# A change to a kernel

A Trainium2 kernel in raw Bass. Each change is traced through the code before it is run; then its result is given, and at the end why.

## The inputs

From the reference program:

~~~python
kernel_name = 'mk_adaln_d1_jaxref_r4_bd0e4c'
~~~

The reference program's inputs, by name, type and shape:

~~~text
L0_attn_hidden_states: float32 [4, 1024, 256]
L0_attn_Wq: float32 [256, 256]
L0_attn_Wk: float32 [256, 256]
L0_attn_Wv: float32 [256, 256]
L0_attn_Wg: float32 [256, 256]
L0_attn_Wo: float32 [256, 256]
L0_attn_lepe_w: float32 [256, 1, 5]
L0_attn_lepe_b: float32 [256]
L0_ffn_router_weight: float32 [32, 256]
L0_ffn_e_score_bias: float32 [32]
L0_ffn_gate_up_proj: float32 [32, 256, 256]
L0_ffn_down_proj: float32 [32, 256, 128]
L0_ffn_shared_gate_w: float32 [256, 256]
L0_ffn_shared_up_w: float32 [256, 256]
L0_ffn_shared_down_w: float32 [256, 256]
L0_c: float32 [4, 256]
L0_wmod: float32 [256, 1536]
~~~

## The kernel

This version passes the check below. Parts that the changes do not touch are left out, as marked.

~~~python
from contextlib import ExitStack
import numpy as np
import concourse.bass as bass
from concourse import mybir
F32 = mybir.dt.float32
I32 = mybir.dt.int32
U32 = mybir.dt.uint32
ALU = mybir.AluOpType
ACT = mybir.ActivationFunctionType
AX_X = mybir.AxisListType.X
PE, DVE = mybir.EngineType.PE, mybir.EngineType.DVE
P = 128
B, S, D = 4, 1024, 256
H, DK = 8, 32
HW = DK // 2
C = D // P
HC = H // C
VW = P + 2
TILES = S // P
HALF = 512
HALVES = S // HALF
TPH = HALF // P
PAIRS = TILES // 2
T = B * S
NT = T // P
TAPS = 5
PAD = TAPS // 2
E, I, TOPK = 32, 128, 6
WCOLS = C * 2 * I + D
DOWN = C * 2 * I
MOD = 6 * D
EPS = 1e-5
GATE_MIN = 0.25
NORM_MIN = 1e-12
SENTINEL, MARK = -3e38, -2e38
RSQRT_SEED = float(0x5F3759DF)
ROW = D + E + 1
REGION = T + P
BLOCKS = T * TOPK // P + E
SUMS = 3
OUT_ROWS = T + P
BUF = 8
SUM_OF = [u % SUMS for u in range(BUF)]
ADDS = [SUM_OF.count(i) for i in range(SUMS)]
NTH_ADD = [SUM_OF[:u].count(SUM_OF[u]) for u in range(BUF)]
ROUNDS = BLOCKS // BUF
LAPS = 2
UNROLL = LAPS * BUF
PART = TPH
PARTS = NT // PART
ORDER = [0, 1, PARTS - 2, PARTS - 1] + list(range(2, PARTS - 2))
BEFORE = 7
LINKS = 58
def adaln_block_kernel(nc, x, w_q, w_k, w_v, w_g, w_o, lepe_w, lepe_b, w_router, e_bias, w_experts,
                       w_sg, w_su, w_sd, c_t, w_mod, rope_dim, consts, rank_consts, out):
    ctx = ExitStack()
    with ctx:
        def sb(name, shape, dt=F32):
            return ctx.enter_context(nc.sbuf_tensor(name, shape, dt))
        def psum(name, shape):
            return ctx.enter_context(nc.psum_tensor(name, shape, F32))
        def sem(name):
            return ctx.enter_context(nc.semaphore(name))
        rows = nc.dram_tensor("expert_rows", ((E + 1) * REGION, ROW), F32, kind="Internal").ap()
        h2_cols = nc.dram_tensor("h2_cols", (PARTS - 2, P, C, HALF), F32, kind="Internal").ap()
        sums = [nc.dram_tensor(f"expert_sums{i}", (OUT_ROWS, D), F32, kind="Internal").ap() for i in range(SUMS)]
        ps_narrow = psum("ps_narrow", [P, 2, 512])
        ps_wide = psum("ps_wide", [P, 2, 2, 512])
        ps_kv = psum("ps_kv", [P, C, 512])
# ... lines 70 to 72 left out
        ident = cst[:, 0:P]
# ... lines 74 to 78 left out
        before = rcst[:, 0:P]
        ones = rcst[:, P:2 * P]
        base1 = rcst[:, 2 * P:2 * P + E]
        tok0 = rcst[:, 2 * P + E:2 * P + E + TILES]
        block_no = rcst[0:E, 2 * P + E + TILES:2 * P + E + TILES + BLOCKS]
        pad_no = rcst[:, 2 * P + E + TILES + BLOCKS:2 * P + E + TILES + BLOCKS + 1]
        pad_row = sb("pad_row", [P, ROW])
        seen = sb("seen", [P, TILES + 1, E])
        ecol = sb("ecol", [E, 4])
        ecol_i = sb("ecol_i", [E, 2], I32)
        after_blk = sb("after_blk", [E, BLOCKS])
        tab_f = sb("tab_f", [1, 3, BLOCKS])
        table = sb("table", [1, 2, BLOCKS], I32)
        pad_f = sb("pad_f", [1, E])
        pad_at = sb("pad_at", [1, E], I32)
        ARENA = 37500
        arena = sb("arena", [P, ARENA])
        at = [0]
        def take(*shape, overlay=None, rows_=P):
            n = int(np.prod(shape))
            o = at[0] if overlay is None else overlay
            if overlay is None:
                at[0] += n
            assert o + n <= ARENA, (o, n)
            v = arena[0:rows_, o:o + n]
            if len(shape) == 2:
                v = v.rearrange("p (a b) -> p a b", a=shape[0])
            if len(shape) == 3:
                v = v.rearrange("p (a b c) -> p a b c", a=shape[0], b=shape[1])
            return v
        wall = take(E, WCOLS)
        wall_end = at[0]
        at[0] = 0
        fin = [[take(PART, D) for _ in range(SUMS)] for _ in range(PARTS)]
        assert at[0] <= wall_end
        at[0] = 0
        wq = take(C, D)
# ... lines 116 to 122 left out
        EARLY = at[0] // WCOLS
# ... lines 124 to 151 left out
        at[0] = max(at[0], wall_end)
# ... lines 153 to 155 left out
        yb = take(BUF, D, overlay=h2t_at)
        h2_at = at[0]
        h2 = take(TILES, D)
        wgu = take(4, DOWN, overlay=h2_at)
        hrow_at = at[0]
        hrow = take(TILES, ROW)
        xb = take(BUF, ROW, overlay=hrow_at)
# ... lines 163 to 172 left out
        rs_y = take(TILES)
        rs_t = take(TILES)
        mx = take(TILES)
        logit = take(TILES, E)
        prob = take(TILES, E)
        psm = take(TILES)
        score = take(TILES, E + 2)
        left = take(TILES, E + 2)
        top8 = take(TILES, 8)
        comb = take(TILES, E)
        mask = take(TILES, E)
        slot8 = take(TILES, 8)
        tok = take(TILES)
        routing_end, at[0] = at[0], routing_at
        xbt = take(2, C * P)
        hsil = take(2, P)
        hmid = take(2, P)
        at[0] = max(at[0], routing_end)
        wsg = take(C, D)
        wsu = take(C, D)
        wsd = take(C, D)
# ... lines 194 to 197 left out
        LATE = -(-C * HALF // WCOLS)
        mid = [own, take(C, HALF, overlay=(E - LATE) * WCOLS)] + (at_rows + [own]) * 2
        slot_i = sb("slot_i", [P, TILES, 8], U32)
        spare_v, spare_a, spare_p = sb("spare_v", [P, 1]), sb("spare_a", [P, 4]), sb("spare_p", [P, 2])
        s_zero = sem("s_sums_zeroed")
        s_held, s_spare = sem("s_gpsimd_held"), sem("s_spare_zeroed")
        dest = sb("dest", [P, BUF], U32)
        s_w_mod, s_w_proj, s_w = sem("s_modulation_in"), sem("s_projections_in"), sem("s_weights_in")
# ... lines 206 to 209 left out
        s_wall = sem("s_experts_in")
# ... lines 211 to 215 left out
        s_pad_row = sem("s_pad_row")
# ... lines 217 to 248 left out
        s_table = sem("s_table")
        s_xb = [sem(f"s_block_in{i}") for i in range(BUF)]
        s_xbt, s_xbc = sem("s_block_transposed"), sem("s_block_copied")
        s_wgu = sem("s_block_weights_copied")
        s_gu, s_hs, s_hm = sem("s_gate_up"), sem("s_silu"), sem("s_mid")
        s_y, s_yc = sem("s_down"), sem("s_down_weighted")
        s_dest = sem("s_dest")
        s_put = [sem(f"s_added_to_sum{i}") for i in range(SUMS)]
        s_fin = [sem(f"s_outputs_in{i}") for i in range(PARTS)]
        s_pair, s_res = sem("s_pair_added"), sem("s_result")
        block = ctx.enter_context(nc.Block())
        x_v = x.rearrange("b (t p) d -> b p t d", p=P)
        out_v = out.rearrange("b (t p) d -> p (b t) d", p=P)
        GATES = 2 * D
        MOD_LOADS = [(ct, c_t), (wmod[:, :, 0:GATES], w_mod[:, :, 0:GATES])]
        PROJ_LOADS = [(cst[:], consts), (wq, w_q), (wk, w_k), (rdim, rope_dim), (wv, w_v), (wg, w_g),
                      (wmod[:, :, GATES:], w_mod[:, :, GATES:])]
        LOADS = [(rcst[:], rank_consts), (wo, w_o), (lw, lepe_w), (lb, lepe_b), (wr, w_router), (ebias, e_bias)]
        SHARED_LOADS = [(wsg, w_sg), (wsu, w_su), (wsd, w_sd)]
        WAIT_MOD, WAIT_PROJ, WAIT_W = 16 * len(MOD_LOADS), 16 * len(PROJ_LOADS), 16 * len(LOADS)
        def rounds(engine, body):
            body(0, True, False, True)
            with engine.Fori(1, B - 1) as b:
                body(b, True, True, True)
            body(B - 1, True, True, False)
            body(B, False, True, False)
        def expert_of(engine, j):
            return nc.values_load(table[0:1, 0, bass.ds(j, 1)], engines=(engine,), min_val=0, max_val=E - 1,
                                  skip_runtime_bounds_check_because="the table's experts are kept under E when it is made")
        @block.sync
        def _(sp):
# ... lines 280 to 290 left out
            def keep_h2(b):
                sp.wait_ge(s_h2t, (b + 1) * PAIRS)
                for hf in range(HALVES):
                    sp.dma_start(h2_cols[b * HALVES + hf], h2t[:, :, hf * HALF:(hf + 1) * HALF]).then_inc(s_stored, 16)
            for i in range(SUMS):
                sp.dma_start(sums[i].rearrange("(t p) d -> p t d", p=P),
                             pad_row[:, None, 0:D].to_broadcast([P, OUT_ROWS // P, D])).then_inc(s_zero, 16)
            for dst, src in SHARED_LOADS:
                sp.dma_start(dst, src).then_inc(s_shared_in, 16)
            def load_h2(i):
                sp.dma_start(shared_in[i], h2_cols[ORDER[i]]).then_inc(s_h2p[i], 16)
# ... lines 302 to 329 left out
            def load_blocks(g, first_round):
                for u in range(BUF):
                    j = g * BUF + u
                    at_row = sp.value_load(table[0:1, 1, bass.ds(j, 1)], min_val=0, max_val=E * REGION)
                    if not first_round:
                        sp.wait_ge(s_yc, j - BUF + 1)
                    sp.dma_start(xb[:, u, :], rows[bass.ds(at_row, P), :]).then_inc(s_xb[u], 16)
            load_blocks(0, True)
            sp.wait_ge(s_su, 6)
            load_h2(7)
            with sp.Fori(1, ROUNDS) as g:
                load_blocks(g, False)
            for i in range(SUMS):
                sp.wait_ge(s_put[i], 16 * ADDS[i] * ROUNDS)
            sp.wait_ge(s_y, BLOCKS)
            for n in range(PARTS):
                first = ORDER[n] * PART * P
                for k in range(SUMS):
                    sp.dma_start(fin[n][k], sums[k][first:first + PART * P, :].rearrange(
                        "(t p) d -> p t d", p=P)).then_inc(s_fin[n], 16)
        @block.gpsimd
        def _(pool):
            def hold(n):
                pool.wait_ge(s_held, n + 1)
                nc.gpsimd.tensor_tensor(spare_p[:, 0:1], spare_p[:, 1:2], spare_p[:, 1:2], ALU.add).then_inc(s_held, 1)
            nc.gpsimd.memset(spare_p[:], 0.0).then_inc(s_held, 1)
            with pool.Fori(0, B) as b:
                pool.wait_ge(s_slot, b + 2)
                pool.wait_ge(s_hrow, b + 2)
                hold(2 * b)
                for t in range(TILES):
                    for k in range(TOPK):
                        nc.gpsimd.indirect_dma_start(rows, bass.IndirectOffsetOnAxis(ap=slot_i[:, t, k:k + 1], axis=0),
                                                     hrow[:, t, :], None, bounds_check=E * REGION - 1,
                                                     oob_is_err=True).then_inc(s_scat, 16)
                pool.wait_ge(s_scat, (b + 1) * (16 * TILES * TOPK))
                hold(2 * b + 1)
            pool.wait_ge(s_zero, 16 * SUMS)
            def add_blocks(g, first_round):
                for u in range(BUF):
                    j = g * BUF + u
                    pool.wait_ge(s_dest, j + 1)
                    pool.wait_ge(s_yc, j + 1)
                    to = SUM_OF[u]
                    if not (first_round and NTH_ADD[u] == 0):
                        pool.wait_ge(s_put[to], 16 * ADDS[to] * g + 16 * NTH_ADD[u])
                    hold(j + 2 * B)
                    nc.gpsimd.indirect_dma_start(sums[to], bass.IndirectOffsetOnAxis(ap=dest[:, u:u + 1], axis=0),
                                                 yb[:, u, :], None, bounds_check=OUT_ROWS - 1, oob_is_err=True,
                                                 compute_op=ALU.add).then_inc(s_put[to], 16)
            add_blocks(0, True)
            with pool.Fori(1, ROUNDS) as g:
                add_blocks(g, False)
            for n in range(PARTS):
                pool.wait_ge(s_fin[n], 16 * SUMS)
                nc.gpsimd.tensor_tensor(fin[n][1], fin[n][1], fin[n][2], ALU.add).then_inc(s_pair, 1)
        @block.scalar
        def _(act):
            act.wait_ge(s_spare, 1)
            act.wait_ge(s_w_mod, WAIT_MOD)
            nc.scalar.activation(sc, ct, ACT.Silu).then_inc(s_cond, 1)
            def alone(n):
                nc.scalar.copy(spare_a[:, n:n + 1], spare_a[:, 3:4])
# ... lines 393 to 408 left out
            def shared_silu(i):
                act.wait_ge(s_sg, i + 1)
                if i == 2:
                    act.wait_ge(s_hrow, B + 1)
                if i >= 4:
                    act.wait_ge(s_sd, i - 3 if i > 4 else 1)
                nc.scalar.activation(mid[i], ps_wide[:, 0], ACT.Silu).then_inc(s_sgs, 1)
# ... lines 416 to 418 left out
                def copy_h1(b, p):
                    act.wait_ge(s_tr, b * PAIRS + p + 1)
                    for c in range(C):
                        last = nc.scalar.activation(h1t[:, c, p * 2 * P:(p + 1) * 2 * P],
                                                    ps_narrow[:, p % 2, c * 2 * P:(c + 1) * 2 * P], ACT.Identity,
                                                    bias=mod_bcol[:, c:c + 1], scale=mod_bcol[:, C + c:C + c + 1])
                    last.then_inc(s_h1, 1)
                def copy_kv(p):
                    act.wait_ge(s_kvt, b * PAIRS + p + 1)
                    nc.scalar.copy(k_sb[:, 2 * p:2 * p + 2, :], ps_wide[:, p % 2, 0].rearrange("p (t d) -> p t d", d=D))
                    nc.scalar.copy(v_sb[:, 2 * p:2 * p + 2, :, 0:P],
                                   ps_wide[:, p % 2, 1].rearrange("p (t c n) -> p t c n", c=C, n=P)).then_inc(s_kvc, 1)
                def copy_vt(hf, slot):
                    act.wait_ge(s_vp, b * HALVES + hf + 1)
                    for c in range(C):
                        last = nc.scalar.activation(vt[:, c, PAD + hf * HALF:PAD + (hf + 1) * HALF], ps_wide[:, slot, c],
                                                    ACT.Identity, accum_out=vsum_h[:, c, hf:hf + 1])
                    last.then_inc(s_vt, 1)
                def copy_g(hf, slot):
                    act.wait_ge(s_gp, b * HALVES + hf + 1)
                    nc.scalar.copy(gt[:, :, hf * HALF:(hf + 1) * HALF], ps_wide[:, slot]).then_inc(s_g, 1)
# ... lines 440 to 470 left out
                def copy_rows():
                    act.wait_ge(s_held, 2 * b - 1)
                    nc.scalar.copy(hrow[:, :, 0:D], h2).then_inc(s_hrow, 1)
                def exponentials():
                    act.wait_ge(s_lgm, b)
                    nc.scalar.activation(prob, logit, ACT.Exp).then_inc(s_exp, 1)
# ... lines 477 to 505 left out
            def copy_block(j, u, early):
                act.wait_ge(s_xbt, j + 1)
                if not early:
                    act.wait_ge(s_gu, j - 1)
                nc.scalar.copy(xbt[:, u % 2, :], ps_narrow[:, u % 2, 0:C * P]).then_inc(s_xbc, 1)
            def silu(j, u, early):
                act.wait_ge(s_gu, j + 1)
                if not early:
                    act.wait_ge(s_hm, j - 1)
                nc.scalar.activation(hsil[:, u % 2, :], ps_wide[:, 0, u % 2, 0:P], ACT.Silu).then_inc(s_hs, 1)
            def steps(g, first, last):
                for u in range(UNROLL):
                    j = g * UNROLL + u
                    if not (last and u == UNROLL - 1):
                        copy_block(j + 1, u + 1, first and u == 0)
                    silu(j, u, first and u < 2)
            G = BLOCKS // UNROLL
            copy_block(0, 0, True)
            steps(0, True, False)
            with act.Fori(1, G - 1) as g:
                steps(g, False, False)
            steps(G - 1, False, True)
            def put_out(n):
                act.wait_ge(s_res, n + 1)
                tiles = slice(ORDER[n] * PART, (ORDER[n] + 1) * PART)
                act.dma_start(out_v[:, tiles, :], x2[:, tiles, :]).then_inc(s_out, 16)
# ... lines 532 to 537 left out
        def _(pe):
# ... lines 539 to 547 left out
            def mod_rows(b):
                if b:
                    pe.wait_ge(s_mod_row, b)
                else:
                    pe.wait_ge(s_cond_spread, 1)
                for n in range(2):
                    for c in range(C):
                        last = mm(ps_kv[:, n], sc_b[:, c * B + b, :], wmod[:, c, GATES + n * HALF:GATES + (n + 1) * HALF],
                                  start=(c == 0), stop=(c == C - 1))
                last.then_inc(s_mod_sums, 1)
            def shared(w, i, slot, done):
                for m in range(C):
                    for c in range(C):
                        last = mm(ps_wide[:, slot, m], w[:, c, m * P:(m + 1) * P], shared_in[i][:, c, :],
                                  start=(c == 0), stop=(c == C - 1))
                last.then_inc(done, 1)
            def shared_gate(i):
                if i not in (2, 3):
                    pe.wait_ge(s_h2p[i], 16)
                if i:
                    pe.wait_ge(s_sgs, i)
                else:
                    pe.wait_ge(s_shared_in, 16 * len(SHARED_LOADS))
                    pe.wait_ge(s_x2, B * HALVES - 1)
                shared(wsg, i, 0, s_sg)
            def shared_up(i):
                if i:
                    pe.wait_ge(s_sm, i)
                else:
                    pe.wait_ge(s_x2, B * HALVES)
                shared(wsu, i, 1, s_su)
# ... lines 579 to 588 left out
                def turn(src, ready, done, first, p):
                    pe.wait_ge(ready, first + p + 1)
                    for i in range(2):
                        for c in range(C):
                            last = nc.tensor.transpose(ps_narrow[:, p % 2, c * 2 * P + i * P:c * 2 * P + (i + 1) * P],
                                                       src[:, 2 * p + i, c * P:(c + 1) * P], ident)
                    last.then_inc(done, 1)
# ... lines 596 to 604 left out
                def project(w, rhs, hf, slot, done):
                    for m in range(C):
                        for c in range(C):
                            last = mm(ps_wide[:, slot, m], w[:, c, m * P:(m + 1) * P], rhs[:, c, hf * HALF:(hf + 1) * HALF],
                                      start=(c == 0), stop=(c == C - 1))
                    last.then_inc(done, 1)
                def project_out(hf):
                    for i in range(TPH):
                        t = hf * TPH + i
                        for c in range(C):
                            last = mm(ps_wide[:, hf, i // 2, (i % 2) * D:(i % 2 + 1) * D], num[:, hf, c, i * P:(i + 1) * P],
                                      wo_g[:, c, :], start=(c == 0), stop=(c == C - 1))
                    last.then_inc(s_wo, 1)
                def rank():
                    pe.wait_ge(s_mask, b)
                    mm(ps_narrow[:, 1, 0:TILES * E], before, mask, start=True, stop=False)
                    mm(ps_narrow[:, 1, 0:TILES * E], ones, seen[:, 0:TILES, :], start=False, stop=True).then_inc(s_rank, 1)
# ... lines 622 to 712 left out
                    def numerators(hf):
                        for m in range(C):
                            last = mm(ps_kv[:, m] if hf else ps_wide[:, 1, m], kvm[:, m, :],
                                      qt[:, m, hf * HALF:(hf + 1) * HALF], start=True, stop=True)
                        last.then_inc(s_num, 1)
                    def broadcast(hf):
                        for m in range(C):
                            last = mm(ps_wide[:, hf, m], head_rows[:, m * P:(m + 1) * P],
                                      rden_x[:, hf * TPH:(hf + 1) * TPH, :], start=True, stop=True)
                        last.then_inc(s_rdb, 1)
# ... lines 723 to 737 left out
                def turn_next(p):
                    if p == 1 and back:
                        pe.wait_ge(s_taken, b + 1)
                    if p >= 2:
                        pe.wait_ge(s_h1, (b + 1) * PAIRS + p - 1)
                    turn(xhat, s_xhat, s_tr, (b + 1) * PAIRS, p)
# ... lines 744 to 773 left out
            def turn_block(j, n, u, early):
                pe.wait_ge(s_xb[u], (n + 1) * 16)
                if not early:
                    pe.wait_ge(s_xbc, j - 1)
                for c in range(C):
                    last = nc.tensor.transpose(ps_narrow[:, u % 2, c * P:(c + 1) * P], xb[:, u, c * P:(c + 1) * P], ident)
                last.then_inc(s_xbt, 1)
            def gate_up(j, u, early):
                pe.wait_ge(s_xbc, j + 1)
                pe.wait_ge(s_wgu, j + 1)
                if not early:
                    pe.wait_ge(s_hm, j - 1)
                for half in range(2):
                    for c in range(C):
                        first = c * 2 * I + half * I
                        last = mm(ps_wide[:, 0, u % 2, half * P:(half + 1) * P], wgu[:, u % 4, first:first + I],
                                  xbt[:, u % 2, c * P:(c + 1) * P], start=(c == 0), stop=(c == C - 1))
                last.then_inc(s_gu, 1)
            def down(j, e, u, early):
                pe.wait_ge(s_hm, j + 1)
                if not early:
                    pe.wait_ge(s_yc, j - 1)
                mm(ps_wide[:, 1, u % 2, 0:D], hmid[:, u % 2, :], wall[:, bass.ds(e, 1), DOWN:DOWN + D],
                   start=True, stop=True).then_inc(s_y, 1)
            def steps(g, first, last):
                for u in range(UNROLL):
                    j = g * UNROLL + u
                    if not (last and u == UNROLL - 1):
                        turn_block(j + 1, g * LAPS + (u + 1) // BUF, (u + 1) % BUF, first and u == 0)
                    gate_up(j, u, first and u < 2)
                    if not (first and u < 1):
                        down(j - 1, expert_of(PE, j - 1), (u - 1) % BUF, first and u < 3)
            G = BLOCKS // UNROLL
            turn_block(0, 0, 0, True)
            steps(0, True, False)
            with pe.Fori(1, G - 1) as g:
                steps(g, False, False)
            steps(G - 1, False, True)
            down(BLOCKS - 1, expert_of(PE, BLOCKS - 1), BUF - 1, False)
            pe.wait_ge(s_yc, BLOCKS)
            shared_gate(BEFORE)
            shared_up(BEFORE)
# ... lines 816 to 822 left out
        def _(dve):
            v = nc.vector
            linked = [0, 0]
            def link(ins):
                ins.then_inc(s_link, 1)
                linked[1] += 1
                dve.wait_ge(s_link, linked[0] + linked[1])
            def alone():
                v.memset(spare_v[:], 0.0)
# ... lines 832 to 839 left out
            def first_norm(b):
                for t in range(TILES):
                    last = v.tensor_scalar(xhat[:, t:t + 1, :], x2[:, bass.ds(b * TILES + t, 1), :], neg_mean[0][:, t:t + 1],
                                           rs_y[:, t:t + 1], ALU.add, ALU.mult)
                    if t % 2:
                        last.then_inc(s_xhat, 1)
                v.tensor_copy(mod_bcol[:, :, None], mod_col[:, :, bass.ds(b, 1)]).then_inc(s_bcol, 1)
            v.memset(spare_a[:], 0.0).then_inc(s_spare, 1)
            link(v.memset(pad_row[:], 0.0))
            v.memset(seen[:, 0, :], 0.0)
            v.memset(score[:, :, E:E + 2], SENTINEL).then_inc(s_slot, 1)
            v.memset(rden, 0.0).then_inc(s_taken, 1)
            v.memset(vt[:, :, 0:PAD], 0.0)
            v.memset(vt[:, :, PAD + S:PAD + S + PAD], 0.0)
# ... lines 854 to 860 left out
                                 1.0, None, ALU.add))
            first_norm(0)
            dve.wait_ge(s_w, WAIT_W)
            v.tensor_copy(pad_row[:, D + E:ROW], pad_no).then_inc(s_pad_row, 1)
            v.tensor_copy(tok, tok0)
            dve.wait_ge(s_w_proj, WAIT_PROJ)
            def mod_rows(b):
                dve.wait_ge(s_mod_sums, b + 2)
                for i in (0, 3):
                    src = ps_kv[:, i // 2, (i % 2) * D:(i % 2 + 1) * D]
                    size, sign = gate_tmp[:, 0, :], gate_tmp[:, 1, :]
                    link(v.tensor_copy(sign, src))
                    link(v.scalar_tensor_tensor(size, sign, -1.0, sign, ALU.mult, ALU.max))
                    v.tensor_scalar(size, size, GATE_MIN, None, ALU.max)
                    link(v.tensor_scalar(sign, sign, 0.0, 2.0, ALU.is_ge, ALU.mult))
                    link(v.scalar_tensor_tensor(mod_row[:, b, i, :], sign, -1.0, size, ALU.add, ALU.mult))
                v.tensor_copy(mod_row[:, b, 1, :], ps_kv[:, 0, D:2 * D])
                v.tensor_scalar(mod_row[:, b, 2, :], ps_kv[:, 1, 0:D], 1.0, None, ALU.add).then_inc(s_mod_row, 1)
            def gate_of(n):
                return mod_row[:, n * PART // TILES, 3:4, :].to_broadcast([P, PART, D])
            def shared_mid(i):
                dve.wait_ge(s_sgs, i + 1)
                dve.wait_ge(s_su, i + 1)
                v.tensor_tensor(mid[i], mid[i], ps_wide[:, 1], ALU.mult).then_inc(s_sm, 1)
            def shared_add(i):
                dve.wait_ge(s_sd, i + 1)
                by_tile = ps_kv[:].rearrange("p a (t d) -> p (a t) d", d=D)
                part = x2[:, ORDER[i] * PART:(ORDER[i] + 1) * PART, :]
                link(v.tensor_tensor(by_tile, by_tile, gate_of(ORDER[i]), ALU.mult))
                v.tensor_tensor(part, part, by_tile, ALU.add).then_inc(s_sx, 1)
            def body(b, front, back, follows):
# ... lines 892 to 913 left out
                def add_o(hf):
                    dve.wait_ge(s_wo, b * HALVES + hf + 1)
                    part = x2[:, bass.ds(b * TILES + hf * TPH, TPH), :]
                    v.tensor_tensor(part, part, ps_wide[:, hf].rearrange("p a (t d) -> p (a t) d", d=D), ALU.add).then_inc(s_x2, 1)
                def softmax():
                    dve.wait_ge(s_lg, b)
                    lg = ps_narrow[:, 0, 0:TILES * E].rearrange("p (t e) -> p t e", e=E)
                    link(v.tensor_reduce(mx, lg, AX_X, ALU.max))
                    v.tensor_tensor(logit, lg, mx[:, :, None].to_broadcast(wide), ALU.subtract).then_inc(s_lgm, 1)
# ... lines 923 to 943 left out
                def take_ranks():
                    dve.wait_ge(s_rank, b)
                    v.tensor_tensor(comb, ps_narrow[:, 1, 0:TILES * E].rearrange("p (t e) -> p t e", e=E),
                                    base1[:, None, :].to_broadcast(wide), ALU.add).then_inc(s_taken, 1)
                    dve.wait_ge(s_taken, b + 1)
                    link(v.tensor_tensor(comb, comb, mask, ALU.mult))
                def slots():
# ... lines 951 to 958 left out
                    link(v.tensor_scalar(psm, psm, NORM_MIN, None, ALU.max))
                    link(v.reciprocal(psm, psm))
                    v.tensor_tensor(hrow[:, :, D:D + E], comb, psm[:, :, None].to_broadcast(wide), ALU.mult)
                    link(v.tensor_copy(hrow[:, :, D + E:ROW], tok[:, :, None]))
                    v.tensor_scalar(tok, tok, float(S), None, ALU.add).then_inc(s_slot, 1)
                def center():
                    for t in range(TILES):
                        last = v.scalar_tensor_tensor(h2[:, t:t + 1, :], x2[:, bass.ds(a * TILES + t, 1), :],
                                                      neg_mean[1][:, t:t + 1], mod_row[:, bass.ds(a, 1), 2, :], ALU.add, ALU.mult)
                    link(last)
                def modulate():
                    for t in range(TILES):
                        last = v.scalar_tensor_tensor(h2[:, t:t + 1, :], h2[:, t:t + 1, :], rs_y[:, t:t + 1],
                                                      mod_row[:, bass.ds(a, 1), 1, :], ALU.mult, ALU.add)
                        if t % 2:
                            last.then_inc(s_h2, 1)
# ... lines 975 to 1014 left out
                def norm_next():
                    inverse_roots(0, b + 1)
                    dve.wait_ge(s_qk, b * 4 + 4)
                    first_norm(b + 1)
# ... lines 1019 to 1095 left out
            link(v.scalar_tensor_tensor(tab_f[:, 2, :], f_e, float(REGION), tab_f[:, 1, :], ALU.mult, ALU.add))
            v.tensor_scalar(table[:, 1, :], tab_f[:, 2, :], float(E * REGION), None, ALU.min).then_inc(s_table, 1)
            dve.wait_ge(s_table, 2)
            def places(j, n, u):
                dve.wait_ge(s_xb[u], (n + 1) * 16)
                if not (isinstance(n, int) and n == 0):
                    to = SUM_OF[u]
                    dve.wait_ge(s_put[to], 16 * ADDS[to] * (n - 1) + 16 * (NTH_ADD[u] + 1))
                v.tensor_copy(dest[:, u:u + 1], xb[:, u, D + E:ROW]).then_inc(s_dest, 1)
            def copy_weights(j, e, u, early):
                if not early:
                    dve.wait_ge(s_gu, j - 3)
                v.tensor_copy(wgu[:, u % 4:u % 4 + 1, :], wall[:, bass.ds(e, 1), 0:DOWN]).then_inc(s_wgu, 1)
            def middle(j, u, early):
                dve.wait_ge(s_hs, j + 1)
                if not early:
                    dve.wait_ge(s_y, j - 1)
                v.tensor_tensor(hmid[:, u % 2, :], hsil[:, u % 2, :], ps_wide[:, 0, u % 2, P:2 * P], ALU.mult).then_inc(s_hm, 1)
            def weigh(j, e, u):
                dve.wait_ge(s_y, j + 1)
                v.tensor_scalar(yb[:, u, :], ps_wide[:, 1, u % 2, 0:D], xb[:, u, bass.ds(e + D, 1)], None,
                                ALU.mult).then_inc(s_yc, 1)
            def steps(g, first, last):
                expert = {}
                for u in range(UNROLL):
                    j = g * UNROLL + u
                    if not (last and u >= UNROLL - 2):
                        expert[u + 2] = expert_of(DVE, j + 2)
                        copy_weights(j + 2, expert[u + 2], u + 2, first and u < 2)
                    middle(j, u % BUF, first and u < 2)
                    if u < 3 and not (first and u < 1) and u - 1 not in expert:
                        expert[u - 1] = expert_of(DVE, j - 1)
                    if not (first and u < 1):
                        weigh(j - 1, expert[u - 1], (u - 1) % BUF)
                    if not (last and u == UNROLL - 1):
                        places(j + 1, g * LAPS + (u + 1) // BUF, (u + 1) % BUF)
            G = BLOCKS // UNROLL
            shared_add(1)
            for i in range(2, BEFORE):
                shared_mid(i)
                if i == BEFORE - 1:
                    dve.wait_ge(s_wall, 16 * E)
                    for j in range(2):
                        copy_weights(j, expert_of(DVE, j), j, True)
                shared_add(i)
            places(0, 0, 0)
            steps(0, True, False)
            with dve.Fori(1, G - 1) as g:
                steps(g, False, False)
            steps(G - 1, False, True)
            weigh(BLOCKS - 1, expert_of(DVE, BLOCKS - 1), BUF - 1)
            def finish(n):
                dve.wait_ge(s_fin[n], 16 * SUMS)
                f = fin[n]
                part = x2[:, ORDER[n] * PART:(ORDER[n] + 1) * PART, :]
                dve.wait_ge(s_pair, n + 1)
                link(v.tensor_tensor(f[0], f[0], f[1], ALU.add))
                link(v.tensor_tensor(f[0], f[0], gate_of(ORDER[n]), ALU.mult))
                dve.wait_ge(s_sx, n + 1)
                v.tensor_tensor(part, part, f[0], ALU.add).then_inc(s_res, 1)
            for n in range(PARTS):
                i = BEFORE + n
# ... lines 1158 to 1162 left out
def kernel(**inputs):
    import concourse.bacc as bacc
    from concourse.bass_utils import run_bass_kernel_spmd
    def get(name):
        return np.asarray(inputs[name])
    def columns(w):
        return np.ascontiguousarray(w.T.reshape(-1, P, w.shape[0]).transpose(1, 0, 2))
    def by_feature(a):
        return np.ascontiguousarray(a.reshape(C, P, -1).transpose(1, 0, 2))
# ... lines 1172 to 1178 left out
    rope_dim = np.ascontiguousarray(np.tile(cos_sin.transpose(2, 0, 1), (H, 1, 1)))
# ... lines 1180 to 1210 left out
    args = [nc.dram_tensor(name, a.shape, mybir.dt.from_np(a.dtype), kind="ExternalInput").ap() for name, a in arrays.items()]
    out = nc.dram_tensor("out", (B, S, D), F32, kind="ExternalOutput").ap()
# ... lines 1213 to 1216 left out
~~~

## The check

Each version is built for the chip and then run in the instruction-level simulator with its race detector on. The run must end, and the outputs must be finite and agree with the reference within bounds. A version can fail by a data race, a semaphore race, a deadlock, NaN or inf, wrong values, a read of memory that it has not written, or a refusal by the build. The simulator fills memory that was never written with NaN and refuses most reads of bytes that still belong to an earlier tile. The race detector takes semaphore waits and drains, with what follows from them, as order. Queue order serves between TensorE's matmuls and transposes, except in the row-tile case below; on another engine it does not order a compute instruction's write after an earlier compute instruction's read, whatever the distance. It also counts as data races, when nothing orders them, two engines on one PSUM bank and 32-partition quadrant, reads included; two matmuls from different row tiles of one tiling mode into one bank and quadrant; and two Pool instructions in which different Q7 cores both read or both write the same 16 partitions, the cores being counted from each operand's start partition. A wait on an engine's compute instruction covers its earlier compute instructions. Most reads of SBUF or PSUM bytes last written under another tensor's name are refused, padding included.

## Change 1, to the kernel above

~~~diff
--- before.py
+++ after.py
@@ -34,23 +34,22 @@
 NORM_MIN = 1e-12
 SENTINEL, MARK = -3e38, -2e38
 RSQRT_SEED = float(0x5F3759DF)
-ROW = D + E + 1
+ROW = D + 2 * E
 REGION = T + P
 BLOCKS = T * TOPK // P + E
-SUMS = 3
-OUT_ROWS = T + P
+OUT_ROWS = TOPK * T + P
 BUF = 8
-SUM_OF = [u % SUMS for u in range(BUF)]
-ADDS = [SUM_OF.count(i) for i in range(SUMS)]
-NTH_ADD = [SUM_OF[:u].count(SUM_OF[u]) for u in range(BUF)]
+SHIFTS = [1, 2, 4, 8, 16]
+LEAD = SHIFTS[-1]
 ROUNDS = BLOCKS // BUF
+FIN = 4
 LAPS = 2
 UNROLL = LAPS * BUF
 PART = TPH
 PARTS = NT // PART
 ORDER = [0, 1, PARTS - 2, PARTS - 1] + list(range(2, PARTS - 2))
 BEFORE = 7
-LINKS = 58
+LINKS = 63
 def adaln_block_kernel(nc, x, w_q, w_k, w_v, w_g, w_o, lepe_w, lepe_b, w_router, e_bias, w_experts,
                        w_sg, w_su, w_sd, c_t, w_mod, rope_dim, consts, rank_consts, out):
     ctx = ExitStack()
@@ -63,7 +62,7 @@
             return ctx.enter_context(nc.semaphore(name))
         rows = nc.dram_tensor("expert_rows", ((E + 1) * REGION, ROW), F32, kind="Internal").ap()
         h2_cols = nc.dram_tensor("h2_cols", (PARTS - 2, P, C, HALF), F32, kind="Internal").ap()
-        sums = [nc.dram_tensor(f"expert_sums{i}", (OUT_ROWS, D), F32, kind="Internal").ap() for i in range(SUMS)]
+        outs = nc.dram_tensor("expert_outs", (OUT_ROWS, D), F32, kind="Internal").ap()
         ps_narrow = psum("ps_narrow", [P, 2, 512])
         ps_wide = psum("ps_wide", [P, 2, 2, 512])
         ps_kv = psum("ps_kv", [P, C, 512])
@@ -86,12 +85,10 @@
         seen = sb("seen", [P, TILES + 1, E])
         ecol = sb("ecol", [E, 4])
         ecol_i = sb("ecol_i", [E, 2], I32)
-        after_blk = sb("after_blk", [E, BLOCKS])
-        tab_f = sb("tab_f", [1, 3, BLOCKS])
         table = sb("table", [1, 2, BLOCKS], I32)
         pad_f = sb("pad_f", [1, E])
         pad_at = sb("pad_at", [1, E], I32)
-        ARENA = 37500
+        ARENA = 38620
         arena = sb("arena", [P, ARENA])
         at = [0]
         def take(*shape, overlay=None, rows_=P):
@@ -109,7 +106,7 @@
         wall = take(E, WCOLS)
         wall_end = at[0]
         at[0] = 0
-        fin = [[take(PART, D) for _ in range(SUMS)] for _ in range(PARTS)]
+        fin = [[take(PART, D) for _ in range(TOPK)] for _ in range(FIN)]
         assert at[0] <= wall_end
         at[0] = 0
         wq = take(C, D)
@@ -156,7 +153,6 @@
         yb = take(BUF, D, overlay=h2t_at)
         h2_at = at[0]
         h2 = take(TILES, D)
-        wgu = take(4, DOWN, overlay=h2_at)
         hrow_at = at[0]
         hrow = take(TILES, ROW)
         xb = take(BUF, ROW, overlay=hrow_at)
@@ -173,6 +169,7 @@
         rs_y = take(TILES)
         rs_t = take(TILES)
         mx = take(TILES)
+        logit_at = at[0]
         logit = take(TILES, E)
         prob = take(TILES, E)
         psm = take(TILES)
@@ -180,13 +177,18 @@
         left = take(TILES, E + 2)
         top8 = take(TILES, 8)
         comb = take(TILES, E)
-        mask = take(TILES, E)
+        counted = [take(TILES, LEAD + E) for _ in range(3)]
+        mask = counted[0][:, :, LEAD:]
         slot8 = take(TILES, 8)
         tok = take(TILES)
+        tab_f = take(3, BLOCKS, overlay=logit_at, rows_=1)
+        after_blk = take(BLOCKS, overlay=logit_at + 3 * BLOCKS, rows_=E)
+        assert logit_at + 4 * BLOCKS <= at[0]
         routing_end, at[0] = at[0], routing_at
         xbt = take(2, C * P)
         hsil = take(2, P)
         hmid = take(2, P)
+        hmid_t = take(2, P)
         at[0] = max(at[0], routing_end)
         wsg = take(C, D)
         wsu = take(C, D)
@@ -199,7 +201,6 @@
         mid = [own, take(C, HALF, overlay=(E - LATE) * WCOLS)] + (at_rows + [own]) * 2
         slot_i = sb("slot_i", [P, TILES, 8], U32)
         spare_v, spare_a, spare_p = sb("spare_v", [P, 1]), sb("spare_a", [P, 4]), sb("spare_p", [P, 2])
-        s_zero = sem("s_sums_zeroed")
         s_held, s_spare = sem("s_gpsimd_held"), sem("s_spare_zeroed")
         dest = sb("dest", [P, BUF], U32)
         s_w_mod, s_w_proj, s_w = sem("s_modulation_in"), sem("s_projections_in"), sem("s_weights_in")
@@ -249,11 +250,11 @@
         s_table = sem("s_table")
         s_xb = [sem(f"s_block_in{i}") for i in range(BUF)]
         s_xbt, s_xbc = sem("s_block_transposed"), sem("s_block_copied")
-        s_wgu = sem("s_block_weights_copied")
         s_gu, s_hs, s_hm = sem("s_gate_up"), sem("s_silu"), sem("s_mid")
-        s_y, s_yc = sem("s_down"), sem("s_down_weighted")
+        s_ht, s_htc = sem("s_mid_turned"), sem("s_mid_turned_copied")
+        s_y, s_yc = sem("s_down"), sem("s_down_copied")
         s_dest = sem("s_dest")
-        s_put = [sem(f"s_added_to_sum{i}") for i in range(SUMS)]
+        s_put = [sem(f"s_outputs_put{i}") for i in range(BUF)]
         s_fin = [sem(f"s_outputs_in{i}") for i in range(PARTS)]
         s_pair, s_res = sem("s_pair_added"), sem("s_result")
         block = ctx.enter_context(nc.Block())
@@ -292,9 +293,6 @@
                 sp.wait_ge(s_h2t, (b + 1) * PAIRS)
                 for hf in range(HALVES):
                     sp.dma_start(h2_cols[b * HALVES + hf], h2t[:, :, hf * HALF:(hf + 1) * HALF]).then_inc(s_stored, 16)
-            for i in range(SUMS):
-                sp.dma_start(sums[i].rearrange("(t p) d -> p t d", p=P),
-                             pad_row[:, None, 0:D].to_broadcast([P, OUT_ROWS // P, D])).then_inc(s_zero, 16)
             for dst, src in SHARED_LOADS:
                 sp.dma_start(dst, src).then_inc(s_shared_in, 16)
             def load_h2(i):
@@ -332,20 +330,22 @@
                     j = g * BUF + u
                     at_row = sp.value_load(table[0:1, 1, bass.ds(j, 1)], min_val=0, max_val=E * REGION)
                     if not first_round:
-                        sp.wait_ge(s_yc, j - BUF + 1)
+                        sp.wait_ge(s_dest, j - BUF + 1)
                     sp.dma_start(xb[:, u, :], rows[bass.ds(at_row, P), :]).then_inc(s_xb[u], 16)
             load_blocks(0, True)
             sp.wait_ge(s_su, 6)
             load_h2(7)
             with sp.Fori(1, ROUNDS) as g:
                 load_blocks(g, False)
-            for i in range(SUMS):
-                sp.wait_ge(s_put[i], 16 * ADDS[i] * ROUNDS)
+            for u in range(BUF):
+                sp.wait_ge(s_put[u], 16 * ROUNDS)
             sp.wait_ge(s_y, BLOCKS)
             for n in range(PARTS):
+                if n >= FIN:
+                    sp.wait_ge(s_res, n - FIN + 1)
                 first = ORDER[n] * PART * P
-                for k in range(SUMS):
-                    sp.dma_start(fin[n][k], sums[k][first:first + PART * P, :].rearrange(
+                for k in range(TOPK):
+                    sp.dma_start(fin[n % FIN][k], outs[k * T + first:k * T + first + PART * P, :].rearrange(
                         "(t p) d -> p t d", p=P)).then_inc(s_fin[n], 16)
         @block.gpsimd
         def _(pool):
@@ -364,25 +364,17 @@
                                                      oob_is_err=True).then_inc(s_scat, 16)
                 pool.wait_ge(s_scat, (b + 1) * (16 * TILES * TOPK))
                 hold(2 * b + 1)
-            pool.wait_ge(s_zero, 16 * SUMS)
-            def add_blocks(g, first_round):
-                for u in range(BUF):
-                    j = g * BUF + u
-                    pool.wait_ge(s_dest, j + 1)
-                    pool.wait_ge(s_yc, j + 1)
-                    to = SUM_OF[u]
-                    if not (first_round and NTH_ADD[u] == 0):
-                        pool.wait_ge(s_put[to], 16 * ADDS[to] * g + 16 * NTH_ADD[u])
-                    hold(j + 2 * B)
-                    nc.gpsimd.indirect_dma_start(sums[to], bass.IndirectOffsetOnAxis(ap=dest[:, u:u + 1], axis=0),
-                                                 yb[:, u, :], None, bounds_check=OUT_ROWS - 1, oob_is_err=True,
-                                                 compute_op=ALU.add).then_inc(s_put[to], 16)
-            add_blocks(0, True)
-            with pool.Fori(1, ROUNDS) as g:
-                add_blocks(g, False)
+            for j in range(BLOCKS):
+                u = j % BUF
+                pool.wait_ge(s_dest, j + 1)
+                pool.wait_ge(s_yc, j + 1)
+                nc.gpsimd.indirect_dma_start(outs, bass.IndirectOffsetOnAxis(ap=dest[:, u:u + 1], axis=0),
+                                             yb[:, u, :], None, bounds_check=OUT_ROWS - 1,
+                                             oob_is_err=True).then_inc(s_put[u], 16)
             for n in range(PARTS):
-                pool.wait_ge(s_fin[n], 16 * SUMS)
-                nc.gpsimd.tensor_tensor(fin[n][1], fin[n][1], fin[n][2], ALU.add).then_inc(s_pair, 1)
+                f = fin[n % FIN]
+                pool.wait_ge(s_fin[n], 16 * TOPK)
+                nc.gpsimd.tensor_tensor(f[4], f[4], f[5], ALU.add).then_inc(s_pair, 1)
         @block.scalar
         def _(act):
             act.wait_ge(s_spare, 1)
@@ -513,18 +505,27 @@
                 if not early:
                     act.wait_ge(s_hm, j - 1)
                 nc.scalar.activation(hsil[:, u % 2, :], ps_wide[:, 0, u % 2, 0:P], ACT.Silu).then_inc(s_hs, 1)
+            def copy_down(j, n, u):
+                act.wait_ge(s_y, j + 1)
+                if not (isinstance(n, int) and n == 0):
+                    act.wait_ge(s_put[u % BUF], n * 16)
+                nc.scalar.copy(yb[:, u % BUF, :], ps_wide[:, 1, u % 2, 0:D]).then_inc(s_yc, 1)
             def steps(g, first, last):
                 for u in range(UNROLL):
                     j = g * UNROLL + u
                     if not (last and u == UNROLL - 1):
                         copy_block(j + 1, u + 1, first and u == 0)
                     silu(j, u, first and u < 2)
+                    if not (first and u < 2):
+                        copy_down(j - 2, g * LAPS + (u - 2) // BUF, (u - 2) % UNROLL)
             G = BLOCKS // UNROLL
             copy_block(0, 0, True)
             steps(0, True, False)
             with act.Fori(1, G - 1) as g:
                 steps(g, False, False)
             steps(G - 1, False, True)
+            for j in (BLOCKS - 2, BLOCKS - 1):
+                copy_down(j, ROUNDS - 1, j)
             def put_out(n):
                 act.wait_ge(s_res, n + 1)
                 tiles = slice(ORDER[n] * PART, (ORDER[n] + 1) * PART)
@@ -778,38 +779,51 @@
                 for c in range(C):
                     last = nc.tensor.transpose(ps_narrow[:, u % 2, c * P:(c + 1) * P], xb[:, u, c * P:(c + 1) * P], ident)
                 last.then_inc(s_xbt, 1)
-            def gate_up(j, u, early):
+            def gate_up(j, e, u, early):
                 pe.wait_ge(s_xbc, j + 1)
-                pe.wait_ge(s_wgu, j + 1)
                 if not early:
                     pe.wait_ge(s_hm, j - 1)
-                for half in range(2):
-                    for c in range(C):
-                        first = c * 2 * I + half * I
-                        last = mm(ps_wide[:, 0, u % 2, half * P:(half + 1) * P], wgu[:, u % 4, first:first + I],
-                                  xbt[:, u % 2, c * P:(c + 1) * P], start=(c == 0), stop=(c == C - 1))
+                for c in range(C):
+                    last = mm(ps_wide[:, 0, u % 2, 0:2 * I], xbt[:, u % 2, c * P:(c + 1) * P],
+                              wall[:, bass.ds(e, 1), c * 2 * I:(c + 1) * 2 * I], start=(c == 0), stop=(c == C - 1))
                 last.then_inc(s_gu, 1)
-            def down(j, e, u, early):
+            def turn_mid(j, u, early):
                 pe.wait_ge(s_hm, j + 1)
                 if not early:
+                    pe.wait_ge(s_htc, j - 1)
+                nc.tensor.transpose(ps_kv[:, u % 2, 0:P], hmid[:, u % 2, :], ident).then_inc(s_ht, 1)
+            def down(j, e, u, early):
+                pe.wait_ge(s_htc, j + 1)
+                if not early:
                     pe.wait_ge(s_yc, j - 1)
-                mm(ps_wide[:, 1, u % 2, 0:D], hmid[:, u % 2, :], wall[:, bass.ds(e, 1), DOWN:DOWN + D],
+                mm(ps_wide[:, 1, u % 2, 0:D], hmid_t[:, u % 2, :], wall[:, bass.ds(e, 1), DOWN:DOWN + D],
                    start=True, stop=True).then_inc(s_y, 1)
             def steps(g, first, last):
+                expert = {0: expert_of(PE, g * UNROLL)}
+                if not first:
+                    expert[-2] = expert_of(PE, g * UNROLL - 2)
+                    expert[-1] = expert_of(PE, g * UNROLL - 1)
                 for u in range(UNROLL):
                     j = g * UNROLL + u
                     if not (last and u == UNROLL - 1):
                         turn_block(j + 1, g * LAPS + (u + 1) // BUF, (u + 1) % BUF, first and u == 0)
-                    gate_up(j, u, first and u < 2)
+                    gate_up(j, expert[u], u, first and u < 2)
+                    if u < UNROLL - 1:
+                        expert[u + 1] = expert_of(PE, j + 1)
                     if not (first and u < 1):
-                        down(j - 1, expert_of(PE, j - 1), (u - 1) % BUF, first and u < 3)
+                        turn_mid(j - 1, (u - 1) % 2, first and u < 3)
+                    if not (first and u < 2):
+                        down(j - 2, expert[u - 2], u, first and u < 4)
+                return expert
             G = BLOCKS // UNROLL
             turn_block(0, 0, 0, True)
             steps(0, True, False)
             with pe.Fori(1, G - 1) as g:
                 steps(g, False, False)
-            steps(G - 1, False, True)
-            down(BLOCKS - 1, expert_of(PE, BLOCKS - 1), BUF - 1, False)
+            expert = steps(G - 1, False, True)
+            turn_mid(BLOCKS - 1, (BLOCKS - 1) % 2, False)
+            for u in (UNROLL - 2, UNROLL - 1):
+                down(BLOCKS - UNROLL + u, expert[u], u, False)
             pe.wait_ge(s_yc, BLOCKS)
             shared_gate(BEFORE)
             shared_up(BEFORE)
@@ -847,6 +861,8 @@
             v.memset(spare_a[:], 0.0).then_inc(s_spare, 1)
             link(v.memset(pad_row[:], 0.0))
             v.memset(seen[:, 0, :], 0.0)
+            for m in counted:
+                v.memset(m[:, :, 0:LEAD], 0.0)
             v.memset(score[:, :, E:E + 2], SENTINEL).then_inc(s_slot, 1)
             v.memset(rden, 0.0).then_inc(s_taken, 1)
             v.memset(vt[:, :, 0:PAD], 0.0)
@@ -861,8 +877,9 @@
                                  1.0, None, ALU.add))
             first_norm(0)
             dve.wait_ge(s_w, WAIT_W)
-            v.tensor_copy(pad_row[:, D + E:ROW], pad_no).then_inc(s_pad_row, 1)
-            v.tensor_copy(tok, tok0)
+            v.tensor_scalar(pad_row[:, D + E:ROW], pad_no.to_broadcast([P, E]), float(OUT_ROWS - P - T), None,
+                            ALU.add).then_inc(s_pad_row, 1)
+            v.tensor_scalar(tok, tok0, -float(T), None, ALU.add)
             dve.wait_ge(s_w_proj, WAIT_PROJ)
             def mod_rows(b):
                 dve.wait_ge(s_mod_sums, b + 2)
@@ -959,7 +976,11 @@
                     link(v.tensor_scalar(psm, psm, NORM_MIN, None, ALU.max))
                     link(v.reciprocal(psm, psm))
                     v.tensor_tensor(hrow[:, :, D:D + E], comb, psm[:, :, None].to_broadcast(wide), ALU.mult)
-                    link(v.tensor_copy(hrow[:, :, D + E:ROW], tok[:, :, None]))
+                    for n, shift in enumerate(SHIFTS):
+                        src, dst = counted[(n + 1) % 2 + 1 if n else 0], counted[n % 2 + 1]
+                        link(v.tensor_tensor(dst[:, :, LEAD:], src[:, :, LEAD:], src[:, :, LEAD - shift:LEAD - shift + E], ALU.add))
+                    link(v.scalar_tensor_tensor(hrow[:, :, D + E:ROW], dst[:, :, LEAD:], float(T),
+                                                tok[:, :, None].to_broadcast(wide), ALU.mult, ALU.add))
                     v.tensor_scalar(tok, tok, float(S), None, ALU.add).then_inc(s_slot, 1)
                 def center():
                     for t in range(TILES):
@@ -1096,60 +1117,48 @@
             link(v.scalar_tensor_tensor(tab_f[:, 2, :], f_e, float(REGION), tab_f[:, 1, :], ALU.mult, ALU.add))
             v.tensor_scalar(table[:, 1, :], tab_f[:, 2, :], float(E * REGION), None, ALU.min).then_inc(s_table, 1)
             dve.wait_ge(s_table, 2)
-            def places(j, n, u):
-                dve.wait_ge(s_xb[u], (n + 1) * 16)
-                if not (isinstance(n, int) and n == 0):
-                    to = SUM_OF[u]
-                    dve.wait_ge(s_put[to], 16 * ADDS[to] * (n - 1) + 16 * (NTH_ADD[u] + 1))
-                v.tensor_copy(dest[:, u:u + 1], xb[:, u, D + E:ROW]).then_inc(s_dest, 1)
-            def copy_weights(j, e, u, early):
-                if not early:
-                    dve.wait_ge(s_gu, j - 3)
-                v.tensor_copy(wgu[:, u % 4:u % 4 + 1, :], wall[:, bass.ds(e, 1), 0:DOWN]).then_inc(s_wgu, 1)
-            def middle(j, u, early):
+            def middle(j, e, u, early):
                 dve.wait_ge(s_hs, j + 1)
                 if not early:
+                    dve.wait_ge(s_ht, j - 1)
+                v.scalar_tensor_tensor(hmid[:, u % 2, :], hsil[:, u % 2, :], xb[:, u % BUF, bass.ds(e + D, 1)],
+                                       ps_wide[:, 0, u % 2, P:2 * P], ALU.mult, ALU.mult).then_inc(s_hm, 1)
+            def places(j, e, n, u):
+                if not (isinstance(n, int) and n == 0):
+                    dve.wait_ge(s_put[u % BUF], n * 16)
+                v.tensor_copy(dest[:, u % BUF:u % BUF + 1], xb[:, u % BUF, bass.ds(e + D + E, 1)]).then_inc(s_dest, 1)
+            def copy_turned(j, u, early):
+                dve.wait_ge(s_ht, j + 1)
+                if not early:
                     dve.wait_ge(s_y, j - 1)
-                v.tensor_tensor(hmid[:, u % 2, :], hsil[:, u % 2, :], ps_wide[:, 0, u % 2, P:2 * P], ALU.mult).then_inc(s_hm, 1)
-            def weigh(j, e, u):
-                dve.wait_ge(s_y, j + 1)
-                v.tensor_scalar(yb[:, u, :], ps_wide[:, 1, u % 2, 0:D], xb[:, u, bass.ds(e + D, 1)], None,
-                                ALU.mult).then_inc(s_yc, 1)
+                v.tensor_copy(hmid_t[:, u % 2, :], ps_kv[:, u % 2, 0:P]).then_inc(s_htc, 1)
             def steps(g, first, last):
-                expert = {}
                 for u in range(UNROLL):
                     j = g * UNROLL + u
-                    if not (last and u >= UNROLL - 2):
-                        expert[u + 2] = expert_of(DVE, j + 2)
-                        copy_weights(j + 2, expert[u + 2], u + 2, first and u < 2)
-                    middle(j, u % BUF, first and u < 2)
-                    if u < 3 and not (first and u < 1) and u - 1 not in expert:
-                        expert[u - 1] = expert_of(DVE, j - 1)
+                    e = expert_of(DVE, j)
+                    middle(j, e, u, first and u < 2)
+                    places(j, e, g * LAPS + u // BUF, u)
                     if not (first and u < 1):
-                        weigh(j - 1, expert[u - 1], (u - 1) % BUF)
-                    if not (last and u == UNROLL - 1):
-                        places(j + 1, g * LAPS + (u + 1) // BUF, (u + 1) % BUF)
+                        copy_turned(j - 1, (u - 1) % 2, first and u < 3)
             G = BLOCKS // UNROLL
             shared_add(1)
             for i in range(2, BEFORE):
                 shared_mid(i)
-                if i == BEFORE - 1:
-                    dve.wait_ge(s_wall, 16 * E)
-                    for j in range(2):
-                        copy_weights(j, expert_of(DVE, j), j, True)
                 shared_add(i)
-            places(0, 0, 0)
             steps(0, True, False)
             with dve.Fori(1, G - 1) as g:
                 steps(g, False, False)
             steps(G - 1, False, True)
-            weigh(BLOCKS - 1, expert_of(DVE, BLOCKS - 1), BUF - 1)
+            copy_turned(BLOCKS - 1, (BLOCKS - 1) % 2, False)
             def finish(n):
-                dve.wait_ge(s_fin[n], 16 * SUMS)
-                f = fin[n]
+                dve.wait_ge(s_fin[n], 16 * TOPK)
+                f = fin[n % FIN]
                 part = x2[:, ORDER[n] * PART:(ORDER[n] + 1) * PART, :]
+                v.tensor_tensor(f[0], f[0], f[1], ALU.add)
+                link(v.tensor_tensor(f[2], f[2], f[3], ALU.add))
+                link(v.tensor_tensor(f[0], f[0], f[2], ALU.add))
                 dve.wait_ge(s_pair, n + 1)
-                link(v.tensor_tensor(f[0], f[0], f[1], ALU.add))
+                link(v.tensor_tensor(f[0], f[0], f[4], ALU.add))
                 link(v.tensor_tensor(f[0], f[0], gate_of(ORDER[n]), ALU.mult))
                 dve.wait_ge(s_sx, n + 1)
                 v.tensor_tensor(part, part, f[0], ALU.add).then_inc(s_res, 1)
~~~

### Trace

1. The diff, in order.
- Constants: `ROW` goes from 289 to 320. `OUT_ROWS` becomes 6*4096+128 = 24704. `SUMS` and its tables go, and `SHIFTS`, `LEAD`=16, `FIN`=4 and `LINKS`=63 come.
- DRAM: three `sums` become one `outs`.
- SBUF: `after_blk` and `tab_f` move into the arena at `logit_at`. `ARENA` is 38620, `fin` is 4x6 tiles, `wgu` goes, `counted` holds `mask`, and `hmid_t` is new.
- Semaphores: `s_zero` and `s_wgu` go. `s_ht` and `s_htc` come. `s_put` is one per slot.
- SP: no zeroing, `xb` reuse on `s_dest`, and `fin` reuse on `s_res`.
- Pool: 224 unrolled plain scatters, without `hold`.
- ACT: `copy_down` writes `yb`.
- PE: gate/up operands swapped, `turn_mid` added, `down` reads `hmid_t`.
- DVE: prefix sums, weighting in `middle`, `copy_turned`, a longer `finish`. The `s_wall` wait and `copy_weights` go.

2. Space. The arena grows by 1120 words, 4480 bytes. `after_blk` (896) and `tab_f` (2688) leave and `pad_row` gains 124, so net growth is 1020 bytes per partition. Inside the arena `hrow` gains 8*31 = 248 words and `counted` gains 1152-256 = 896, together 1144. That needs 24 words of slack in the old 37500, and the full total cannot be formed. `fin` is 4*6*1024 = 24576, and `wall_end` is 32*768 = 24576, so its assert holds exactly.

3. Overlays. `tab_f` plus `after_blk` take 896 words over `logit`, `prob`, `psm`, `score` and part of `left`. Could `xbt`, `hsil`, `hmid` or `hmid_t` overwrite them early? Every block write follows an `xb` load, which needs `table`, and `table` is the last product of `tab_f`. The table's middle lines are left out.

4. Do destinations name distinct rows? The five shifts run counted[0]→1→2→1→2→1. The index `(n + 1) % 2 + 1` gives sources 1, 2, 1, 2 for n=1..4. The 16 leading columns of all three are zeroed, so shift 16 reads zeros or real data. A chosen expert gets count 1..6, and the row is count*T + tok0 - T + b*S. These are six disjoint planes, the last ending at 24575. Pads get `pad_no + 24704 - 128 - 4096`; the old sums had their spare rows from T, so pads fall at 24576+p. All values are exact in fp32.

5. `LINKS`. Five new links are in the per-batch body, and the old copy's link is replaced one for one: 58+5 = 63. Each shift reads its source only after a link. `finish` leaves its first add unlinked, but the next add's link covers it before `f[0]` is read.

6. Matmul meaning. `xbt` is [feature, token], so gate/up now gives [token, 256], with gate in 0:128 and up in 128:256. The output is 256 fp32 columns in one bank. `middle` takes `hsil` from SBUF, a [P,1] scalar from `xb` and one PSUM tensor: one PSUM input, which the Trainium skill's PSUM page permits. `turn_mid` gives [I, token] and `down` gives [token, D], which matches a token-major `yb`.

7. First trips. PE step 0: `turn_block(1)`, `gate_up(0)`. Step 1: `gate_up(1)`, then `turn_mid(0)` on `s_hm`>=1. Step 2: `turn_mid(1)`, then `down(0)` on `s_htc`>=1. DVE step 1: `middle(1)`, `places(1)`, `copy_turned(0)` on `s_ht`>=1. DVE step 2: `middle(2)` wants `s_ht`>=1, already met. ACT step 2: `copy_down(0)` on `s_y`>=1, which PE gives in step 2 once `s_hm` is 2. No cycle.

8. Middle trip, j=32 (g=2, u=0). `expert[-2]` and `expert[-1]` are loaded at the loop head. `turn_mid(31)` waits `s_htc`>=30, so block 29's bank is free. `down(30)` waits `s_yc`>=29, so bank 0 is free. `copy_down(30)` has n = 4 + (-2)//8 = 3 and slot 14%8 = 6, and waits `s_put[6]`>=48, the put of block 22. `places(32)` has n=4 and waits `s_put[0]`>=64, the put of block 24. `copy_turned(31)` waits `s_y`>=30. All are produced in earlier steps.

9. Last trip. PE ends with `turn_mid(223)` in bank 1, then `down(222)` and `down(223)`. ACT ends with n=27, waiting 432 on `s_put[6]` and `s_put[7]`. SP waits 448 on each of eight. The counts match.

10. `xb` reuse. SP waits `s_dest`>=j-7. That covers `middle(j-8)`, which waited on `s_hs`, hence on gate/up, hence on PE's transpose of the slot. DVE no longer waits `s_xb`, but the same chain starts with PE's `s_xb` wait.

11. `ps_kv` was used by `shared_add(6)`. `turn_mid(0)` follows `s_hm`>=1, which DVE raises after that add. At the end `pe.wait_ge(s_yc, BLOCKS)` implies every `copy_turned`. `fin` overwrites `wall` after `s_y`>=224, when PE has finished.

12. The removed `dve.wait_ge(s_wall, 16 * E)` used to reach PE through `s_wgu`. Does PE now read `wall` before it has landed? No printed PE line waits on `s_wall`. PE lines just before `turn_block` are left out, so this stays open and cannot be called a fault.

13. Removed zeroing. `outs` rows 0..24575 are each written once, as every token has six ranks, so the final loads read only written rows. `s_held` stops at 2B+1 and no printed wait needs more.

14. `fin` reuse. For n=4 SP waits `s_res`>=1, after `finish(0)`, which waited on Pool's pair. Pool adds `f[4]` and `f[5]` while DVE handles 0..3, and they meet at `s_pair`.

15. Do two puts hit the same row? Pads of different blocks share rows 24576+p. The used blocks number about 208, so consecutive surplus blocks write all 128 pad rows with only eight-deep reuse between them. The old code ordered puts per sum; now nothing orders j and j+1. The values are all zero, since the pad weight is zero, and the rows are never loaded, so results cannot change. Only the detector could object. The 48 unordered scatters into `rows` in the passing loop show that an indirect write is not charged with the whole tensor. Whether it is charged row by row is not settled there, and this remains the main risk.

16. Weighing. Arithmetic, banks, slots and waits close on the printed lines. No value fault and no cycle appears. If it fails, the first failure would be a data race: the shared pad rows in `outs`, or `wall` if no unseen PE wait exists. The riskiest new SBUF access, `yb` written by ACT, is closed by `act.wait_ge(s_put[u % BUF], n * 16)`. The forecast leans narrowly to a pass.

Verdict before the run: it passes the check (chance of passing: 56 in 100).

### Result

The version failed with a data race.

~~~text
RaceCondition: Single-core race (core 0)
WRITE(expert_outs) without proper synchronization with prior op WRITE(expert_outs) that updates s_outputs_put1 to 16, but this WRITE only waited on s_outputs_put1 >= 0. Both are SDMA packets (numbered per (queue, engine) ring, over the whole run, in the order their producers registered them): prior is packet #193 on SWDGE queue 0 (qPoolDynamic) engine 15; current is packet #194 on SWDGE queue 0 (qPoolDynamic) engine 4: different SDMA engines of one queue, and nothing but a waited semaphore orders packets across engines. Remedy: wait the earlier DMA's semaphore before issuing the later one, or  [cut]
Prior Instruction I-1131 :  PL DMACopy out=[dt.float32@expert_outs_set:[[256, 24704], [1, 256]]] in=[dt.float32@arena_set+24896:[[38620, 128], [1, 256]], dt.uint32@dest_set+1:[[8, 128], [1, 1]], R[Pool_val_24703_1129]] queue=qPoolDynamic mode=Copy oob_is_err=True cce_op=AluOpType.bypass single_packet=False ant_dge_precooked=False  update:S[s_outputs_put1]+=16
Current Instruction I-1136 :  PL DMACopy out=[dt.float32@expert_outs_set:[[256, 24704], [1, 256]]] in=[dt.float32@arena_set+25152:[[38620, 128], [1, 256]], dt.uint32@dest_set+2:[[8, 128], [1, 1]], R[Pool_val_24703_1134]] queue=qPoolDynamic mode=Copy oob_is_err=True cce_op=AluOpType.bypass single_packet=False ant_dge_precooked=False  update:S[s_outputs_put2]+=16
~~~

## Trying a fix

Step 15 names it: pad rows of different blocks coincide. Puts 1 (`dest_set+1`, engine 15) and 2 (`dest_set+2`, engine 4) both write them, and only `s_put1` reaching 16 would order them. Pads need one plane per slot, since `places` already orders slot reuse.

~~~diff
--- before.py
+++ after.py
@@ -38,6 +38,6 @@
 REGION = T + P
 BLOCKS = T * TOPK // P + E
-OUT_ROWS = TOPK * T + P
 BUF = 8
+OUT_ROWS = TOPK * T + BUF * P
 SHIFTS = [1, 2, 4, 8, 16]
 LEAD = SHIFTS[-1]
@@ -1127,5 +1127,6 @@
                 if not (isinstance(n, int) and n == 0):
                     dve.wait_ge(s_put[u % BUF], n * 16)
-                v.tensor_copy(dest[:, u % BUF:u % BUF + 1], xb[:, u % BUF, bass.ds(e + D + E, 1)]).then_inc(s_dest, 1)
+                v.scalar_tensor_tensor(dest[:, u % BUF:u % BUF + 1], pad_no, float((TOPK - 1) * T + u % BUF * P),
+                                       xb[:, u % BUF, bass.ds(e + D + E, 1)], ALU.add, ALU.min).then_inc(s_dest, 1)
             def copy_turned(j, u, early):
                 dve.wait_ge(s_ht, j + 1)
~~~

Real rows stay at most 24575. Stored pads become 25472+q, and the minimum puts slot u's pads in 24576+128u to 24703+128u, distinct within a block. Block j-8 is waited for before `dest` is rewritten. The patch assumes `pad_no` is likely T+p and that the U32 output builds. The `wall` wait of step 12 or another hidden race may still show. Chance of passing: 77 in 100.

The patched version passed the check.

The pass confirms that padding rows were the conflict and that the minimum separates them; it was not run on a chip. The patch cures the fault: neighbouring puts stay in flight together, and blocks that share a slot were already ordered. It gives up only 896 more rows in `outs`. That `pad_no` is T+p rested on a left-out line. The pass agrees with it but does not print it.

## Why change 1 failed

The Trainium skill's page "DMA: Bandwidth & Descriptors" says that nothing orders DMAs across the 16 engines, and that the order an author has is a wait on the completion semaphore. Before the change, `pool.wait_ge(s_put[to], ...)` stood before every add except the first into each sum, so adds that shared a padding row in one sum were ordered.

By the code a chip would not be harmed (not run): pad tokens are zero, the blocks write zeros to those rows, and the final loads stop at row 24575.

The trace in hindsight. Step 15 found the right rows and the removed order, then left the question open. It said "an indirect write is not charged with the whole tensor. Whether it is charged row by row is not settled there". The scatters into `rows` have distinct slots, so they say nothing about writes that share a row. The check's text is the better guide: the race detector takes semaphore waits and drains as order, and no exemption is stated for equal values or unread rows. That the results cannot change, as step 15 argued, is another question.

It also looked only at surplus blocks, after a count of "about 208" used ones that the printed code does not fix. Padding begins in the last partly filled block of an expert, so early blocks can meet too. `pad_row`'s single set of destinations and the missing `s_put` wait showed this before the run.

Step 16 leaned to a pass although this fault was named. The `wall` doubt of step 12 is in no line that the patch touches, and the patched version passed, so the check found no race there.

To carry over. When a change drops the waits between scatters, accumulating or plain, list the rows that several scatters share, padding rows included. Equal values in rows that nobody reads spare the result but not the race check.
